# A change to a kernel

A Trainium2 kernel in raw Bass. Each change is traced through the code before it is run; then its result is given, and at the end why.

## The inputs

From the reference program:

~~~python
kernel_name = 'mk_flamingo_gated_d2_seqx_r4_3807a4'
~~~

The reference program's inputs, by name, type and shape:

~~~text
x: float32 [16, 256, 256]
ctx_1024: float32 [16, 256, 256]
g_xattn: float32 [2]
g_ffn: float32 [2]
L0_xattn_Wq: float32 [256, 256]
L0_xattn_bq: float32 [256]
L0_xattn_Wk: float32 [256, 256]
L0_xattn_bk: float32 [256]
L0_xattn_Wv: float32 [256, 256]
L0_xattn_bv: float32 [256]
L0_xattn_Wo: float32 [256, 256]
L0_xattn_bo: float32 [256]
L0_ffn_gate_w: float32 [8, 256]
L0_ffn_w1: float32 [8, 256, 896]
L0_ffn_w2: float32 [8, 896, 256]
L0_ffn_w3: float32 [8, 256, 896]
L1_xattn_Wq: float32 [256, 256]
L1_xattn_bq: float32 [256]
L1_xattn_Wk: float32 [256, 256]
L1_xattn_bk: float32 [256]
L1_xattn_Wv: float32 [256, 256]
L1_xattn_bv: float32 [256]
L1_xattn_Wo: float32 [256, 256]
L1_xattn_bo: float32 [256]
L1_ffn_router_weight: float32 [16, 256]
L1_ffn_e_bias: float32 [16]
L1_ffn_gate_w: float32 [16, 128, 256]
L1_ffn_up_w: float32 [16, 128, 256]
L1_ffn_down_w: float32 [16, 256, 128]
L1_ffn_sh_gate_w: float32 [256, 256]
L1_ffn_sh_up_w: float32 [256, 256]
L1_ffn_sh_down_w: float32 [256, 256]
~~~

## The kernel

This version passes the check below. Parts that the changes do not touch are left out, as marked.

~~~python
import math
from contextlib import ExitStack
import numpy as np
import concourse.bass as bass
from concourse import mybir
F32 = mybir.dt.float32
I32 = mybir.dt.int32
F16 = mybir.dt.float16
U32 = mybir.dt.uint32
ACT = mybir.ActivationFunctionType
ALU = mybir.AluOpType
AX = mybir.AxisListType
P = 128
D = 256
KT = D // P
B, S = 16, 256
# ... lines 17 to 20 left out
RG = NT // RT
# ... lines 22 to 24 left out
G = H // GH
# ... lines 26 to 34 left out
SCALE_GROUPS = ((0, 2), (2, 4), (4, 8), (8, 12), (12, 16))
# ... lines 36 to 40 left out
def flamingo_kernel(nc, a, out):
# ... lines 42 to 59 left out
    psum = nc.alloc_psum_tensor("ps", [P, 8, 512], F32)
# ... lines 61 to 174 left out
    def scale_step(dve, L, group, k):
        first, end = SCALE_GROUPS[group]
        if L or group or k:
            dve.wait_ge(in_scaled, SCALE_STEPS * (len(SCALE_GROUPS) * L + group) + k)
        if k == 0:
            dve.wait_ge(seq_stats, 4 * (B * L + end))
        scale_ops(nc.vector, slice(first * TT, end * TT), k).then_inc(in_scaled, 1)
# ... lines 182 to 222 left out
    def route_take(act, L, q, bank):
# ... lines 224 to 228 left out
        nc.scalar.activation(rows_xT[L][:, :, q % 4 * S:(q % 4 + 1) * S],
                             psum[:, bank, :].rearrange("p (c s) -> p c s", c=KT), ACT.Copy).then_inc(xT_out, 1)
    def route_upper(act, L, q):
# ... lines 232 to 234 left out
        nc.scalar.activation(row_halves[L][:, n % 3, t0:t0 + TT, 0, :], rows_xn[L][:, q % 2, :, :], ACT.Copy)\
# ... lines 236 to 251 left out
        half = RT // TT * E0
# ... lines 253 to 333 left out
        last = pool.memset(qT2[:, :, :, :, DH:SLOT], 0.0)
# ... lines 335 to 338 left out
        last = pool.memset(kT2[:, :, :, DH:DH + 1], 1.0)
# ... lines 340 to 349 left out
    def setup(v, kT2, qT2, half, later):
# ... lines 351 to 359 left out
        bhis = [later["K1"][:, L, 0:3, :] for L in range(2)]
# ... lines 361 to 372 left out
        with nc.Block() as block:
            @block.sync
            def _(sp):
# ... lines 376 to 397 left out
                for first, end in ((2, 8), (8, 16)):
                    sp.dma_start(x[:, first * TT:end * TT, :], x_dram[:, first * TT:end * TT, :]).then_inc(x_loaded[1], 16)
# ... lines 400 to 440 left out
            def _(act):
                A = nc.scalar.activation
                act.wait_ge(consts_loaded, 32)
                A(gate[:, :], graw[:, :], ACT.Tanh).then_inc(gate_set, 1)
                A(ident16[:, :], ident32[:, :], ACT.Copy)
                for L in range(2):
                    bk, bq, bo = layer_weights[L][4:7]
                    act.wait_ge(weights_in[L], WEIGHTS_IN[L])
                    A(breps[L][:, :, :, :], bcols[L][:, :, :].unsqueeze(3).broadcast_to([P, 2, G, P]), ACT.Copy)\
                        .then_inc(b_rep, 1)
                    for i in range(4):
# ... lines 452 to 454 left out
                        if i < 2:
                            for c in range(KT):
                                last = A(dst[:, c], heads16(L, i)[:, c], ACT.Copy)
                            last.then_inc(w_hi, 1)
                        else:
                            A(dst, raw[L][:, i, :, 0:D], ACT.Copy).then_inc(w_hi, 1)
                    act.wait_ge(b_set, 1)
                    act.wait_ge(b_T, L + 1)
                    for i, t in enumerate((bk, bq)):
                        A(by_head(bhis[L][:, i, :]), bias_rows(L, i), ACT.Copy)
                        A(by_head(t[0:1, :]), bias_rows(L, i)[0:1], ACT.Copy)
                    act.wait_ge(bo_sum, L + 1)
                    A(bo[0:1, :], brows[L][0:1, :], ACT.Copy)
                    A(bhis[L][SLOT:SLOT + 1, 2, :], brows[L][SLOT:SLOT + 1, :], ACT.Copy).then_inc(b_hi, 1)
                act.wait_ge(r_T, 1)
                for i, t in enumerate((cos, sin)):
                    A(t[:, :, :], psum[:, 5, i * 2 * P:(i + 1) * 2 * P].rearrange("p (t n) -> p t n", t=TT)[:, :, 0:DH],
                      ACT.Copy)
# ... lines 473 to 508 left out
    E1, K1, NG = 16, 4, 4
# ... lines 510 to 518 left out
    def open_route1():
        for name, shape, dt in (("space", [P, XB1 * ROWS_T + 2 * 2 * WE1], F16), ("halves", [P, 2, RT, 2, D], F16), ("gather_weight", [P, NT, K1], F32),
                                ("routed_row", [P, NT, K1], U32), ("tile_expert", [P, RG, GROUPS1], I32),
# ... lines 522 to 528 left out
                                ("top", [P, RT, 8], F32), ("top_index", [P, RT, 8], U32), ("top_index_f", [P, RT, K1], F32),
                                ("one_hot", [P, RT, K1, E1], F32), ("chosen", [P, RT, E1], F32),
                                ("chosen16", [P, RT, E1], F16), ("picked", [P, RT, K1, E1], F32), ("weight", [P, RT, K1], F32),
                                ("sum", [P, RT], F32), ("positions", [P, RT * E1 + E1], F32), ("begun", [P, E1, RT], F32),
                                ("tiles", [P, E1], F32), ("part", [P, E1, E1], F32), ("end", [P, E1], F32),
                                ("first", [P, E1], F32), ("expert_row", [P, RT, E1], F32), ("row", [P, RT, K1], F32),
                                ("past", [P, TILES1, E1], F32), ("tile_f", [P, TILES1], F32), ("packed", [P, GROUPS1], F32)):
            r1[name] = r1_stack.enter_context(nc.sbuf_tensor("r1_" + name, shape, dt))
# ... lines 537 to 552 left out
    def route1_choose(dve, n, part):
# ... lines 554 to 594 left out
        if part == 4:
            link1(dve, V.tensor_copy(tf[:, :, :], ti[:, :, 0:K1]))
            link1(dve, V.tensor_tensor(oh[:, :, :, :],
                                       r1["iota"][:, :].unsqueeze(1).unsqueeze(1).broadcast_to([P, RT, K1, E1]),
                                       tf[:, :, :].unsqueeze(3).broadcast_to([P, RT, K1, E1]), ALU.is_equal))
            link1(dve, V.tensor_reduce(r1["chosen"][:, :, :], oh[:, :, :, :].rearrange("p t k e -> p t e k"), AX.X, ALU.add))
            V.tensor_copy(r1["chosen16"][:, :, :], r1["chosen"][:, :, :]).then_inc(m1_ready, 1)
    def route1_place(dve, n, part):
        V = nc.vector
        here = slice(n * RT, (n + 1) * RT)
        pos, tiles, end, first, erow = r1["positions"], r1["tiles"], r1["end"], r1["first"], r1["expert_row"]
        pick, oh, tw, den, tef = r1["picked"], r1["one_hot"], r1["weight"], r1["sum"], r1["tile_f"]
        if part == 0:
# ... lines 608 to 613 left out
            link1(dve, V.tensor_reduce(end[:, :], r1["part"][:, :, :], AX.X, ALU.add))
            link1(dve, V.tensor_tensor(first[:, :], end[:, :], tiles[:, :], ALU.subtract))
        if part == 1:
            link1(dve, V.scalar_tensor_tensor(erow[:, :, :], first[:, :].unsqueeze(1).broadcast_to([P, RT, E1]), float(P),
                                              pos[:, 0:RT * E1].rearrange("p (t e) -> p t e", e=E1), ALU.mult, ALU.add))
            link1(dve, V.tensor_tensor(pick[:, :, :, :], oh[:, :, :, :],
                                       erow[:, :, :].unsqueeze(2).broadcast_to([P, RT, K1, E1]), ALU.mult))
            link1(dve, V.tensor_reduce(r1["row"][:, :, :], pick[:, :, :, :], AX.X, ALU.add))
            V.tensor_scalar(r1["routed_row"][:, here, :], r1["row"][:, :, :], -1.0, None, ALU.add).then_inc(rows_ready, 1)
        if part == 2:
            link1(dve, V.tensor_tensor(r1["past"][:, :, :], end[:, :].unsqueeze(1).broadcast_to([P, TILES1, E1]),
                                       r1["tile_no"][:, :].unsqueeze(2).broadcast_to([P, TILES1, E1]), ALU.is_le))
            link1(dve, V.tensor_reduce(tef[:, :], r1["past"][:, :, :], AX.X, ALU.add))
        if part == 3:
# ... lines 628 to 632 left out
            link1(dve, V.tensor_tensor(pick[:, :, :, :], oh[:, :, :, :],
                                       r1["scores"][:, n % 2].unsqueeze(2).broadcast_to([P, RT, K1, E1]), ALU.mult))
            V.tensor_copy(r1["tile_expert"][:, n, :], r1["packed"][:, :]).then_inc(te_ready, 1)
        if part == 4:
# ... lines 637 to 640 left out
            link1(dve, V.tensor_tensor(tw[:, :, :], tw[:, :, :], den[:, :].unsqueeze(2).broadcast_to([P, RT, K1]),
# ... lines 642 to 660 left out
    def take_positions1(act, n, bank):
        if n:
            act.wait_ge(rows_ready, n)
        nc.scalar.activation(r1["positions"][:, :], psum[:, bank, 128:128 + RT * E1 + E1], ACT.Copy).then_inc(pos1_out, 1)
    def route1_scatter(pool, n, j, halves):
        t, k = j // K1, j % K1
# ... lines 667 to 684 left out
    def combine(dve, yb, m, k):
        if k == 0:
            dve.wait_ge(got[m % NB], 64 * (m // NB + 1))
        else:
            dve.wait_ge(combined, 4 * m + 2)
        for t in range(TT):
            xt = x[:, m * TT + t, :]
            nc.vector.scalar_tensor_tensor(xt, yb[:, m % NB, t, k, :], gw[:, m * TT + t, k:k + 1], xt,
                                           ALU.mult, ALU.add).then_inc(combined, 1)
    def attention(L):
# ... lines 695 to 708 left out
        K1 = sb("K1", [P, 4, G, S], F16)
# ... lines 710 to 733 left out
        if not causal_band:
            setup(v, kT2, qT2, half, dict(probs=pr, o=o, ctx=xin, xn=xn, on=on, K1=K1))
# ... lines 736 to 761 left out
        with nc.Block() as block:
            @block.sync
            def _(sp):
# ... lines 765 to 774 left out
                def slots_of_k(m):
                    need(sp, "kh", m)
                    to_slots(m, kT1, K1, "k1")
# ... lines 778 to 829 left out
            def _(pe):
# ... lines 831 to 848 left out
                def scores_and_maxima(i, s):
# ... lines 850 to 870 left out
                    def score(kt, second):
                        q0 = kt * P if causal_band else 0
                        c0 = kt * S
                        for b_, j in enumerate(ja):
                            r = slice(j * SLOT, (j + 1) * SLOT)
                            lhs, rhs = (K2[:, u], Q2[:, :, :]) if second else (K1[:, u], Q1[:, u])
# ... lines 877 to 881 left out
                    def maximum(t):
                        k1_ = (t + 1) * P if causal_band else S
                        c0 = t * P if causal_band else t * S
                        for b_, j in enumerate(jb):
                            r = slice(j * SLOT, (j + 1) * SLOT)
                            last = mm(MX[:, b_, c0:c0 + k1_], Q1[r, w_, g, t * P:(t + 1) * P], K1[r, w_, g, 0:k1_],
# ... lines 888 to 1021 left out
            def _(act):
                A = nc.scalar.activation
                def exp(i, s):
# ... lines 1025 to 1027 left out
                    A(pr[:, g % 2, 2 * jp:2 * jp + 2, :], SC[:, :, 0:SPAN], ACT.Exp,
                      scale=1.0 / math.sqrt(DH)).then_inc(asem["ex"], 1)
                def upper(dst, bank, counter):
                    A(dst, psum[:, bank, :].rearrange("p (c s) -> p c s", c=KT), ACT.Copy).then_inc(asem[counter], 1)
# ... lines 1032 to 1035 left out
                def take(m, k):
                    need(act, "av", m, 2 * k + 1)
                    need(act, "ot", m - 1, 1)
                    A(o[:, 2 * k:2 * k + 2, :], psum[:, 6, :].rearrange("p (g s) -> p g s", g=2), ACT.Copy)\
                     .then_inc(asem["take"], 1)
                bank_of = {b_: psum[:, b_, :].rearrange("p (a d) -> p a d", d=DH) for b_ in (4, 5)}
                def upper_k(m):
                    need(act, "kf" if causal_band else "kp", m)
                    need_slots(act, "k1", m - 1)
                    A(slots_of(kT1).rearrange("p a (u d) -> p a u d", u=2),
                      (heads_of(kf) if causal_band else bank_of[5]).unsqueeze(2).broadcast_to([P, TT * H, 2, DH]),
                      ACT.Copy).then_inc(asem["kh"], 1)
                def upper_q(m):
# ... lines 1049 to 1051 left out
                    A(slots_of(qT2[:, m % 3])[:, :, 0:DH], heads_of(qf) if causal_band else bank_of[4], ACT.Copy)\
                     .then_inc(asem["qdup"], 1)
                    A(slots_of(qT1)[:, :, 0:DH], heads_of(qf) if causal_band else bank_of[4], ACT.Copy)\
                     .then_inc(asem["qh"], 1)
                def norm(m):
                    need(act, "tx", m - 2)
                    group = [first <= m < end for first, end in SCALE_GROUPS].index(True)
                    act.wait_ge(in_scaled, SCALE_STEPS * (len(SCALE_GROUPS) * L + group + 1))
                    for t in range(TT):
                        nt = m * TT + t
                        last = A(xn[:, m % 2, t, :], x[:, nt, :], ACT.Identity, scale=rstd[:, nt:nt + 1],
                                 bias=nmr[:, nt:nt + 1])
                    last.then_inc(asem["xn"], 1)
                def route(i, s):
# ... lines 1066 to 1077 left out
                    if i % 4 == 0 and 0 <= n < 2 and s == 3 and L:
                        act.wait_ge(lg_done, RG + n + 1)
                        A(r1["scores"][:, n % 2, :, :], psum[:, 4, 0:RT * E1].rearrange("p (t e) -> p t e", e=E1), ACT.Exp,
# ... lines 1081 to 1085 left out
                for i in range(-3, B + 2):
                    for s in range(8):
# ... lines 1088 to 1094 left out
                        if s == 0:
# ... lines 1096 to 1099 left out
                            if x2:
                                need(act, "vp", i + 2)
                                need(act, "av", i - 2, 3)
                                A(v[:, (i + 2) % 4].rearrange("p t h r -> p (t h) r")[:, :, 0:DH], bank_of[5],
                                  ACT.Copy).then_inc(asem["vv"], 1)
# ... lines 1105 to 1127 left out
            def _(pool):
# ... lines 1129 to 1141 left out
                def lower_q(m):
                    need(pool, "qh", m)
                    need_slots(pool, "q1", m - 1)
                    first = qT1[:, :, :, :].rearrange("p t h r -> p (t h) r")
                    pool.tensor_tensor(first[:, :, DH:SLOT], qf[:, :, :].rearrange("p t (h d) -> p (t h) d", d=DH),
                                       first[:, :, 0:DH], ALU.subtract).then_inc(asem["ql"], 1)
# ... lines 1148 to 1195 left out
            def _(dve):
# ... lines 1197 to 1257 left out
                for i in range(-3, B + 3):
                    for s in range(8):
# ... lines 1260 to 1307 left out
                        if i in COMBINE_AT[L]:
                            apart = min(4, 8 // len(COMBINE_AT[L][i])) // (2 if i in SCALE_AT[L] else 1)
                            if s // apart < len(COMBINE_AT[L][i]):
                                m, at = COMBINE_AT[L][i][s // apart], s % apart
                                if at == 0 and causal_band:
                                    combine(dve, yb, m, 0)
                                if at == apart // 4 and causal_band:
                                    combine(dve, yb, m, 1)
# ... lines 1316 to 1330 left out
    def moe0():
# ... lines 1332 to 1348 left out
        XB, HB, YB = 3, 4, 2
# ... lines 1350 to 1355 left out
        y = fb("y", [P, YB, CT, D], F32)
# ... lines 1357 to 1363 left out
        GATHERS_BEHIND = {LATE: (0, 6), LATE + 1: (6, 16)}
# ... lines 1365 to 1375 left out
        y_out = sem("m0f_y_out")
        y_sent = [sem(f"m0f_y_sent{u}") for u in range(YB)]
        zeroed = sem("m0f_zeroed")
        LAST = STEPS * FT
        with nc.Block() as block:
# ... lines 1381 to 1417 left out
            def _(pool):
# ... lines 1419 to 1423 left out
                for p in range(STEPS + 1):
# ... lines 1425 to 1436 left out
                    if q >= 0:
                        r0 = ORDER[q][0] * ROWS0 + ORDER[q][1] * CH
                        pool.wait_ge(y_out, q + 1)
                        pool.dma_start(eo[r0:r0 + CH, :].rearrange("(t p) d -> p t d", p=P), y[:, q % YB, :, :])\
                            .then_inc(y_sent[q % YB], 16)
                    if q in GATHERS_BEHIND:
                        first, end = GATHERS_BEHIND[q]
                        for j in range(first, end):
                            if j == 0:
                                pool.wait_ge(w_lo, 6 * E0)
                            if j in (0, 12):
                                for u in range(YB):
                                    done = LATE + j // 12
                                    pool.wait_ge(y_sent[u], 16 * len(range(u, done + 1, YB)))
                            pool.wait_ge(h_done, (q + 1) * FT + 5 + 2 * (j - first) // 3)
                            gather(pool, early, j // 4, j // 2 % 2, j % 2, (LATE + 1 + j // 12) * CH)
                for u in range(YB):
                    pool.wait_ge(y_sent[u], 16 * (STEPS // YB))
                pool.wait_ge(zeroed, 16 * RG * PIECES)
            @block.tensor
            def _(pe):
# ... lines 1458 to 1475 left out
                def down(v):
# ... lines 1477 to 1481 left out
                    if f_ == 0 and q >= 2:
                        pe.wait_ge(y_out, q - 1)
# ... lines 1484 to 1504 left out
            def _(act):
                A = nc.scalar.activation
                def weights(e, i):
# ... lines 1508 to 1511 left out
                    A(wh[:, e % 2, 0, m, cols], wl[:, m, cols], ACT.Copy).then_inc(w_hi, 1)
# ... lines 1513 to 1525 left out
                def split_next_layer(e):
# ... lines 1527 to 1529 left out
                    A(eh[:, e % 2, 0, :], el[:, e % 2, :], ACT.Copy).then_inc(e_hi, 1)
                for v in range(LAST):
# ... lines 1532 to 1536 left out
                    A(hsb[:, v % 2, :], psum[:, v % HB, 0:CH], ACT.Silu).then_inc(s_done, 1)
# ... lines 1538 to 1540 left out
                    A(hT[:, 0, v % FT, :], hp[:, v % 2, :], ACT.Copy).then_inc(hh, 1)
# ... lines 1542 to 1544 left out
            def _(dve):
# ... lines 1546 to 1551 left out
                def take(q):
                    dve.wait_ge(d_done, (q + 1) * FT)
                    if q >= YB:
                        dve.wait_ge(y_sent[q % YB], 16 * (q // YB))
                    bank = 4 + 2 * (q % 2)
                    V.tensor_copy(y[:, q % YB, :, :], psum[:, bank:bank + CT, 0:D]).then_inc(y_out, 1)
# ... lines 1558 to 1564 left out
                for v in range(LAST):
# ... lines 1566 to 1581 left out
                    for first, m in COMBINE_IN.items():
                        if first <= v < first + 2:
                            combine(dve, early, m, v - first)
                        if v == first + 2:
                            row_stats(dve, 1, m)
                        if v == first + 3:
# ... lines 1588 to 1595 left out
        r0_stack.close()
    def moe1():
        WE = WE1
        CH = QT * P
        TILES = TILES1
        ROWS = ROUTED
        GROUPS = GROUPS1
        NR = RG * GROUPS
        JA, JB = 2, 6
        L0, U0 = JA, 2 * JA
        L1, U1 = L0 + NR, U0 + NR
        XB, YB, GB = XB1, 3, 4
        eo = [nc.dram_tensor(f"routed_out{b}", (ROWS, D), F32, kind="Internal").ap() for b in range(RG)]
        stack = ExitStack()
        def sb(name, shape, dt):
            return stack.enter_context(nc.sbuf_tensor("m1_" + name, shape, dt))
        wh, ws = sb("w_halves", [P, 2, E1, WE], F16), shared_weights()
        last_halves = sb("x_halves", [P, RT, 2, D], F16)
        gw, rows, te = r1["gather_weight"], r1["routed_row"], r1["tile_expert"]
        def halves(n):
            return r1["halves"][:, n % 2] if n < 3 else last_halves[:, :, :, :]
        hsb = sb("silu", [P, 2, CH], F32)
        hp = sb("hidden", [P, 2, CH], F32)
        hm = sb("hidden_halves", [P, 2, 2, CH], F16)
        hT = sb("hiddenT", [P, 2, 2, CH], F16)
        xd = sb("rowsT", [P, 2, 2 * KT, CH], F16)
        y = sb("y", [P, YB, QT, D], F32)
        with nc.sbuf_tensor("m1_xn", [P, RT, D], F32) as xn, nc.sbuf_tensor("m1_xT32", [P, KT, RT * P], F32) as xT:
            pass
        yb = sb("gathered", [P, GB, K1, D], F32)
        w_in = w1_in
        xn_ready, xT_done, xT_out = sem("m1_xn_ready"), sem("m1_xT_done"), sem("m1_xT_out")
        x_hi, x_lo = sem("m1_x_hi"), sem("m1_x_lo")
        lg_done, pos_done = sem("m1_logits_done"), sem("m1_positions")
        xp_done, xp_out = sem("m1_rows_turned"), sem("m1_rowsT_out")
        t_done, t_out = sem("m1_hidden_turned"), sem("m1_hiddenT_out")
        y_done, y_out, used = sem("m1_y_done"), sem("m1_y_out"), sem("m1_combined")
        y_sent = [sem(f"m1_y_sent{u}") for u in range(YB)]
        stored = sem("stored")
        H0 = CHUNKS0 * FT0
        X0 = [16 * 2 * len(range(u, CHUNKS0, XB)) for u in range(XB)]
        GOT0 = 64 * (B // NB)
        SCALED = 2 * PAIR_STEPS * (B // 2)
        PIECES_AT = {2: -3, 3: 7}
        PER_GROUP = 4
        PACED = (("scatter", 1, 0, 8, 32), ("scatter", 2, 9, 0, 32), ("gather", 0, 17, 0, 8), ("scatter", 3, 19, 0, 32),
                 ("gather", 0, 27, 8, 32), ("gather", 1, 33, 0, 32), ("gather", 2, 41, 0, 28))
        PAIR_AT = {20: 0, 30: 1, 32: 2, 34: 3, 36: 4, 38: 5, 40: 6, 42: 7, 44: 8, 46: 9, 48: 10}
        COMBINE_BEHIND = {1: 11, 3: 12, 4: 13, 5: 14}
        turned = psum[:, 4, :].bitcast(F16)
        def rows_turned(l, half):
# ... lines 1647 to 1652 stand in the diff
            return 2 * j + i if j < JA else U1 + 2 * (j - JA) + i
        def last_unit(l):
            return 2 * l + 1 if l < L0 else U0 + l - L0 if l < L1 else U1 + 2 * (l - L1) + 1
        def gate_and_up(q):
            pair = psum[:, 2 * (q % 2):2 * (q % 2) + 2, :]
            return tuple(pair[:, m, :].rearrange("p (t f) -> p t f", t=QT) for m in range(2))
        def half_gate_and_up(n):
            parts = psum[:, n % 3, :].rearrange("p (t m f) -> p t m f", t=2, m=2)
            return parts[:, :, 0, :], parts[:, :, 1, :]
        def half_of(t, half):
            return t[:, half * 2 * P:(half + 1) * 2 * P].rearrange("p (t f) -> p t f", t=2)
        def by_tile(t):
            return t.rearrange("p (t f) -> p t f", t=QT)
        with nc.Block() as block:
            @block.sync
            def _(sp):
                def load(r):
                    sp.wait_ge(xp_done, 2 * (L0 + r - XB + 1))
                    if r % GROUPS == 0:
                        sp.wait_ge(sent1[r // GROUPS], RT * K1 * 16)
                    load_routed_rows(sp, r)
                def store(r):
                    sp.wait_ge(y_out, 2 * (L0 + r + 1))
                    r0 = r % GROUPS * CH
                    sp.dma_start(eo[r // GROUPS][r0:r0 + CH, :].rearrange("(t p) d -> p t d", p=P), y[:, r % YB, :, :])\
                      .then_inc(y_sent[r % YB], 16)
                def finish(b):
                    sp.wait_ge(used, RT * K1 * (b + 1))
                    sp.wait_ge(y_out, 2 * (place_of_job(2 * b + 1) + 1))
                    sp.dma_start(out_dram[:, b * RT:(b + 1) * RT, :], x[:, b * RT:(b + 1) * RT, :]).then_inc(stored, 16)
                LAG = XB + 3
                for c in range(4):
                    sp.dma_start(wh[:, :, c * 4:(c + 1) * 4, :], w16[:, :, c * 4:(c + 1) * 4, :]).then_inc(w_in[1], 16)
                for r in range(XB, NR + LAG):
                    if r < NR:
                        load(r)
                    if r >= LAG:
                        store(r - LAG)
                    if r == 42:
                        finish(0)
                for b in range(1, RG):
                    finish(b)
                sp.wait_ge(stored, 16 * RG)
            @block.gpsimd
            def _(pool):
                def scatter(b, first, end):
                    if first == 0:
                        pool.wait_ge(rows_ready, b + 1)
                        pool.wait_ge(x_lo, 2 * (b - 1))
                    for j in range(first, end):
                        route1_scatter(pool, b, j, halves(b))
                def gather(b, first, end):
                    if b == 0 and first == 0:
                        pool.wait_ge(x_lo, 4)
                        pool.wait_ge(lg_done, 2)
                    if first == 0:
                        for u in range(YB):
                            pool.wait_ge(y_sent[u], 16 * (b + 1) * GROUPS // YB)
                    for j in range(first, end):
                        t, k = j // K1, j % K1
                        nt = b * RT + t
                        if nt >= GB and k == 0:
                            pool.wait_ge(used, 2 * K1 * ((nt - GB) // 2 + 1))
# ... lines 1716 to 1720 left out
                OPS = RT * K1
                for r in range(NR):
                    for half in range(2):
                        pool.wait_ge(xp_done, 2 * (L0 + r + 1) + half + 1)
                        for what, b, begin, first, end in PACED:
                            j = first + (r - begin) * PER_GROUP + half * (PER_GROUP // 2)
                            if begin <= r and j < end:
                                what_of = scatter if what == "scatter" else gather
                                what_of(b, j, min(j + PER_GROUP // 2, end))
# ... lines 1730 to 1732 left out
            def _(pe):
# ... lines 1734 to 1756 left out
                def turn_rows(l, half):
                    if l >= L1 + JB:
                        return
                    if l < L0 or l >= L1:
                        j = l if l < L0 else JA + l - L1
                        if half == 0 and j >= 4:
                            pe.wait_ge(x_lo, j - 3)
                        tile = [halves(j // 2)[:, j % 2 * QT + t, :, :].rearrange("p s d -> p (s d)") for t in range(QT)]
                    else:
                        r = l - L0
                        if half == 0:
                            pe.wait_ge(x_in[r % XB], X0[r % XB] + 16 * (r // XB + 1))
                        tile = [rows_of(r)[:, t, :] for t in range(QT)]
                    if L0 < l <= L1:
                        if half and l == L0 + 1:
                            pe.wait_ge(g_done, H0 + through(U0 - 1))
                        else:
                            pe.wait_ge(xp_out, 2 * (l - 1) + (1 if l == L0 + 1 else half) + 1)
                    elif l == L1 + 1 and half == 0:
                        pe.wait_ge(xp_out, 2 * (l - 1) + 1)
                    elif l or half:
                        pe.wait_ge(xp_out, 2 * l + half)
                    for t in range(2):
                        for k in range(2 * KT):
                            last = tr(rows_turned(l, half)[:, (2 * k + t) * P:(2 * k + t + 1) * P],
                                      tile[2 * half + t][:, k * P:(k + 1) * P], ident16[:, :])
                    last.then_inc(xp_done, 1)
                def shared_hidden(j, i):
                    q, l = unit_of_job(j, i), place_of_job(j)
                    pe.wait_ge(xp_out, 2 * (l + 1))
                    pe.wait_ge(w_in[0], 16)
                    if q >= U1 + 2 or 2 <= q < U0:
                        pe.wait_ge(g_done, H0 + through(q - 2))
                    elif q >= U1:
                        pe.wait_ge(g_done, H0 + through(U1 - 1) - 1 + i)
                    for m in range(2):
                        k = 0
                        for d_ in range(KT):
                            for ws_, xs_ in ((0, 0), (0, 1), (1, 0)):
                                w0 = (m * KT + d_) * P
                                last = mm(psum[:, 2 * i + m, :], ws[:, ws_, i, w0:w0 + P],
                                          xd[:, l % 2, xs_ * KT + d_, :], start=k == 0, stop=k == 5)
                                k += 1
                    last.then_inc(h_done, 1)
                def down(l, products):
                    for half in range(2):
                        if l:
                            pe.wait_ge(y_out, 2 * l - 1 + half)
                        for t in (2 * half, 2 * half + 1):
                            k, total = 0, 3 * len(products)
                            for u, experts in products:
                                for hs_, ws_ in ((0, 0), (0, 1), (1, 0)):
                                    w2 = ws[:, ws_, experts[t], 2 * KT * P:WE] if isinstance(experts[t], int) else \
                                        wh[:, ws_, bass.ds(experts[t], 1), 2 * KT * P:WE].rearrange("p a n -> p (a n)")
# ... lines 1811 to 1817 stand in the diff
                def experts_of(r):
                    if r % GROUPS == 0 and r // GROUPS >= 2:
                        pe.wait_ge(te_ready, r // GROUPS + 1)
                    packed = pe.value_load(te[0:1, r // GROUPS, r % GROUPS:r % GROUPS + 1])
                    return [pe.snap((packed >> (4 * t)) & (E1 - 1)) for t in range(QT)]
                def routed_hidden(r, half, experts):
                    l, n = L0 + r, 2 * r + half
                    pe.wait_ge(xp_out, 2 * l + half + 1)
                    pe.wait_ge(g_done, H0 + U0 + n - 2 if n >= 3 else H0 + U0 - 1 + n // 2)
                    for t in (2 * half, 2 * half + 1):
                        k = 0
                        for d_ in range(KT):
                            for xs_, ws_ in ((0, 0), (0, 1), (1, 0)):
                                both = wh[:, ws_, bass.ds(experts[t], 1), 0:2 * KT * P]\
                                    .rearrange("p a (m c n) -> p (a m) c n", m=2, c=KT)[:, :, d_, :]
                                last = mm(psum[:, n % 3, t % 2 * 2 * P:(t % 2 + 1) * 2 * P],
                                          xd[:, l % 2, xs_ * KT + d_, t * P:(t + 1) * P], both,
                                          start=k == 0, stop=k == 5)
                                k += 1
                    last.then_inc(h_done, 1)
                def turn(r):
                    pe.wait_ge(hl, H0 + U0 + r + 1)
                    bank4_free()
                    in_bank4.append((t_out, r + 1))
                    for half in range(2):
                        for t in range(QT):
                            last = tr(turned[:, (half * QT + t) * P:(half * QT + t + 1) * P],
                                      hm[:, r % 2, half, t * P:(t + 1) * P], ident16[:, :])
                    last.then_inc(t_done, 1)
                def routed_down(r, experts):
                    pe.wait_ge(t_out, r + 1)
                    down(L0 + r, [(r % 2, experts)])
                def routing_piece(r):
                    for n, r0 in PIECES_AT.items():
                        if 1 <= r - r0 <= 4:
                            round_of_xT(n, r - r0 - 1)
                        if r - r0 == 5:
                            router_logits(n)
                        if r - r0 == 8:
                            positions(n)
                turn_rows(0, 0)
                turn_rows(0, 1)
                turn_rows(1, 0)
                shared_hidden(0, 0)
                turn_rows(1, 1)
                shared_hidden(0, 1)
                routing_piece(-2)
                shared_hidden(1, 0)
                routing_piece(-1)
                turn_rows(L0, 0)
                shared_hidden(1, 1)
                turn_rows(L0, 1)
                shared_down(0)
                shared_down(1)
                pe.wait_ge(w_in[1], 64)
                experts = {0: experts_of(0)}
                for r in range(NR):
# ... lines 1875 to 1886 stand in the diff
                shared_hidden(JA, 0)
                turn(NR - 1)
                routed_down(NR - 2, experts[NR - 2])
                turn_rows(L1 + 1, 1)
                routed_down(NR - 1, experts[NR - 1])
                shared_hidden(JA, 1)
                turn_rows(L1 + 2, 0)
                shared_hidden(JA + 1, 0)
                turn_rows(L1 + 2, 1)
                shared_hidden(JA + 1, 1)
                shared_down(JA)
                for j in range(JA + 2, JA + JB):
                    turn_rows(place_of_job(j) + 1, 0)
                    shared_hidden(j, 0)
                    turn_rows(place_of_job(j) + 1, 1)
                    shared_hidden(j, 1)
                    shared_down(j - 1)
                shared_down(JA + JB - 1)
            @block.scalar
            def _(act):
                A = nc.scalar.activation
                def normalise(n, half):
                    if half == 0:
                        act.wait_ge(scaled, SCALED - (3 - n) * 2 * PAIR_STEPS)
                    if n == 3:
                        act.wait_ge(xT_done, 2 * half + 2)
                        act.wait_ge(x_lo, half + 1)
                    for t in range(half * QT, (half + 1) * QT):
                        nt = n * RT + t
                        last = A(xn[:, t, :], x[:, nt, :], ACT.Identity, scale=rstd[:, nt:nt + 1], bias=nmr[:, nt:nt + 1])
                    last.then_inc(xn_ready, 1)
                def take(n, k):
                    half, c = k // 2, k % 2
                    if n > 2:
                        act.wait_ge(lg_done, 1)
                    act.wait_ge(xT_done, 4 * (n - 2) + k + 1)
                    A(xT[:, c, half * CH:(half + 1) * CH], psum[:, 4, :], ACT.Copy).then_inc(xT_out, 1)
                def upper(n, half):
                    t0 = half * QT
                    if n == 2:
                        act.wait_ge(sent1[0], RT * K1 * 16)
                    act.wait_ge(xn_ready, 2 * (n - 2) + half + 1)
                    A(halves(n)[:, t0:t0 + QT, 0, :], xn[:, t0:t0 + QT, :], ACT.Copy).then_inc(x_hi, 1)
                def score(n):
                    act.wait_ge(lg_done, n - 1)
                    A(r1["scores"][:, n % 2, :, :], psum[:, 4, 0:RT * E1].rearrange("p (t e) -> p t e", e=E1),
                      ACT.Sigmoid).then_inc(sg_ready, 1)
                def take_positions(n):
                    act.wait_ge(pos_done, n - 1)
                    take_positions1(act, n, 4)
                def take_rows(l, half):
                    if l >= L1 + JB:
                        return
                    act.wait_ge(xp_done, 2 * l + half + 1)
                    if l >= 2:
                        act.wait_ge(h_done, H0 + through(last_unit(l - 2)) - (L0 <= l - 2 < L1 and half == 0))
                    A(xd[:, l % 2, :, half * 2 * P:(half + 1) * 2 * P],
                      rows_turned(l, half).rearrange("p (k s) -> p k s", k=2 * KT), ACT.Copy).then_inc(xp_out, 1)
                def silu(q):
                    act.wait_ge(h_done, H0 + through(q))
                    if q >= 2:
                        act.wait_ge(g_done, H0 + through(q - 2))
                    A(by_tile(hsb[:, q % 2, :]), gate_and_up(q)[0], ACT.Silu).then_inc(s_done, 1)
                def half_silu(r, half):
                    q, n = U0 + r, 2 * r + half
                    act.wait_ge(h_done, H0 + U0 + n + 1)
# ... lines 1953 to 1964 stand in the diff
                            take(n, r - r0 - 1)
                        if r - r0 == 5:
                            score(n)
                        if r - r0 == 8:
                            take_positions(n)
                def routing_behind(r):
                    for n, r0 in PIECES_AT.items():
                        if 0 <= r - r0 <= 1:
                            normalise(n, r - r0)
                        if 2 <= r - r0 <= 3:
                            upper(n, r - r0 - 2)
                take_rows(0, 0)
                take_rows(0, 1)
                take_rows(1, 0)
                silu(0)
                take_rows(1, 1)
                silu(1)
                routing_behind(-3)
                routing_behind(-2)
                silu(2)
                routing_before(-2)
                routing_behind(-1)
                take_rows(L0, 0)
                silu(3)
                routing_before(-1)
                take_rows(L0, 1)
                for r in range(NR):
# ... lines 1992 to 2001 stand in the diff
                evict(NR - 2)
                take_rows(L1 + 1, 1)
                evict(NR - 1)
                silu(U1 + 1)
                take_rows(L1 + 2, 0)
                take_rows(L1 + 2, 1)
                for j in range(1, JB):
                    q = U1 + 2 * j
                    silu(q)
                    take_rows(L1 + j + 2, 0)
                    silu(q + 1)
                    take_rows(L1 + j + 2, 1)
            @block.vector
            def _(dve):
                V = nc.vector
                def lower(n, half):
                    t0 = half * QT
                    dve.wait_ge(x_hi, 2 * (n - 2) + half + 1)
                    V.tensor_tensor(halves(n)[:, t0:t0 + QT, 1, :], xn[:, t0:t0 + QT, :], halves(n)[:, t0:t0 + QT, 0, :],
                                    ALU.subtract).then_inc(x_lo, 1)
                def product(q):
                    dve.wait_ge(s_done, H0 + through(q))
                    if q >= 2:
                        dve.wait_ge(hl, H0 + q - 1)
                    V.tensor_tensor(by_tile(hp[:, q % 2, :]), gate_and_up(q)[1], by_tile(hsb[:, q % 2, :]), ALU.mult)\
                     .then_inc(g_done, 1)
                def half_product(r, half):
                    q, n = U0 + r, 2 * r + half
                    dve.wait_ge(s_done, H0 + U0 + n + 1)
                    dve.wait_ge(hl, H0 + q - 1)
                    V.tensor_tensor(half_of(hp[:, q % 2, :], half), half_gate_and_up(n)[1], half_of(hsb[:, q % 2, :], half),
                                    ALU.mult).then_inc(g_done, 1)
                def split_hidden(q):
                    dst = hm if U0 <= q < U1 else hT
                    dve.wait_ge(g_done, H0 + through(q))
                    if U0 + 2 <= q < U1:
                        dve.wait_ge(t_done, q - U0 - 1)
# ... lines 2039 to 2058 stand in the diff
                                                   ALU.mult, ALU.add).then_inc(used, 1)
                        dve.wait_ge(used, 2 * K1 * pair + 2 * (k + 1))
# ... lines 2061 to 2067 stand in the diff
                                                          gate[:, 3:4], x[:, nt, :], ALU.mult, ALU.add)
                        last.then_inc(y_out, 1)
                    dve.wait_ge(y_out, 2 * (l + 1))
                def products_of_job(j):
                    product(unit_of_job(j, 0))
                    product(unit_of_job(j, 1))
                def split_hidden_of_job(j):
                    split_hidden(unit_of_job(j, 0))
                    split_hidden(unit_of_job(j, 1))
                def routing_piece(r):
                    for n, r0 in PIECES_AT.items():
                        if 3 <= r - r0 <= 4:
                            lower(n, r - r0 - 3)
                        if r - r0 == 6:
                            route1_choose(dve, n, 0)
                            route1_choose(dve, n, 1)
                        if r - r0 == 7:
                            route1_choose(dve, n, 2)
                            route1_choose(dve, n, 3)
                            route1_choose(dve, n, 4)
                        if r - r0 == 9:
                            route1_place(dve, n, 0)
                            route1_place(dve, n, 1)
                        if r - r0 == 10:
                            route1_place(dve, n, 2)
                        if r - r0 == 11:
                            route1_place(dve, n, 3)
                            route1_place(dve, n, 4)
                products_of_job(0)
                split_hidden_of_job(0)
                products_of_job(1)
                add_job(0)
# ... lines 2100 to 2115 stand in the diff
                for j in range(JA + 1, JA + JB):
                    products_of_job(j)
                    add_job(j - 1)
                    split_hidden_of_job(j)
                    if j - JA in COMBINE_BEHIND:
                        combine(COMBINE_BEHIND[j - JA])
                add_job(JA + JB - 1)
                combine(15)
        stack.close()
    attention(0)
    moe0()
    open_route1()
    attention(1)
    moe1()
def _slots(w):
    w = w.reshape(KT, P, G, GH, 1, DH)
    w = np.broadcast_to(w, (KT, P, G, GH, SLOT // DH, DH))
    return np.ascontiguousarray(w.reshape(KT, P, G * P).transpose(1, 0, 2))
def _rows(w):
    return np.ascontiguousarray(w.reshape(-1, P, *w.shape[1:]).swapaxes(0, 1))
def _constants():
    c = {"ident": np.eye(P, dtype=np.float32)}
    r = np.arange(P) % SLOT
    c["hi_rows"] = np.stack([-(r >= DH).astype(np.float32), (r < DH).astype(np.float32)], 1)
    exact = -math.sqrt(DH) * math.log(2.0)
    soft = np.float16(exact)
    rest = np.float16(float(soft) - exact)
    a_, b_ = np.arange(P)[:, None], np.arange(P)[None, :]
    masks = np.zeros((2, P, 4, P), np.float16)
    masks[0, :, 0] = np.where(a_ > b_, soft, rest)
    off = np.float16(-60000.0)
    masks[1, :, 0] = np.where(a_ > b_, off, 0)
    masks[1, :, 1] = np.where(a_ < b_, off, 0)
    masks[1, :, 2] = masks[1, :, 0].T
    masks[1, :, 3] = masks[1, :, 1].T
    k2 = np.zeros((2, GH, SLOT, GH, G, S), np.float16)
    mrows = np.zeros((2, P, TT, G, GH, SLOT), np.float32)
    for j in range(GH):
        k2[:, j, DH, j] = 0.5
        k2[0, j, DH + 1, j, :, P:] = soft
        k2[0, j, DH + 2, j, :, :P] = rest
    mrows[0, :, 0, :, :, DH + 1] = 1.0
    mrows[0, :, 1, :, :, DH + 2] = 1.0
    for L in range(2):
        c[f"L{L}_masks"] = masks[L]
        c[f"L{L}_k2rows"] = k2[L].reshape(P, GH, G, S)
        c[f"L{L}_mrows"] = mrows[L].reshape(P, TT, G, P)
    half = DH // 2
    inv = np.float32(1.0) / np.float32(10000.0) ** (np.arange(half, dtype=np.float32) / np.float32(half))
    ang = np.arange(S, dtype=np.float32)[:, None] * inv[None, :]
    c["iota"] = np.broadcast_to(np.arange(16, dtype=np.float32), (P, 16))
# ... lines 2167 to 2201 left out
def kernel(**inputs):
# ... lines 2203 to 2211 left out
    return r.results[0]["out_x"]
~~~

## The check

Each version is built for the chip and then run in the instruction-level simulator with its race detector on. The run must end, and the outputs must be finite and agree with the reference within bounds. A version can fail by a data race, a semaphore race, a deadlock, NaN or inf, wrong values, a read of memory that it has not written, or a refusal by the build. The simulator fills memory that was never written with NaN and refuses most reads of bytes that still belong to an earlier tile.

## Change 1, to the kernel above

~~~diff
--- before.py
+++ after.py
@@ -1647,6 +1647,8 @@
             return psum[:, 3 if half and L0 < l <= L1 else 5, :].bitcast(F16)
         def through(q):
             return q + 1 if q < U0 else U0 + 2 * (q - U0 + 1) if q < U1 else U0 + 2 * NR + q - U1 + 1
+        def results(l, half):
+            return 2 * l + half + 1 if l < L0 else 2 * L0 + l - L0 + 1 if l < L1 else 2 * L0 + NR + 2 * (l - L1) + half + 1
         def place_of_job(j):
             return j if j < JA else L1 + j - JA
         def unit_of_job(j, i):
@@ -1811,7 +1813,8 @@
                                     last = mm(psum[:, 6 + half, (t % 2) * D:(t % 2 + 1) * D],
                                               hT[:, u, hs_, t * P:(t + 1) * P], w2, start=k == 0, stop=k == total - 1)
                                     k += 1
-                        last.then_inc(y_done, 1)
+                        if half or not L0 <= l < L1:
+                            last.then_inc(y_done, 1)
                 def shared_down(j):
                     pe.wait_ge(hl, H0 + unit_of_job(j, 1) + 1)
                     down(place_of_job(j), [(i, [i] * QT) for i in range(2)])
@@ -1875,12 +1878,12 @@
                     turn_rows(L0 + r + 1, 0)
                     routed_hidden(r, 0, experts[r])
                     routing_piece(r)
-                    if r >= 2:
-                        routed_down(r - 2, experts.pop(r - 2))
                     turn_rows(L0 + r + 1, 1)
                     routed_hidden(r, 1, experts[r])
                     if r + 1 < NR:
                         experts[r + 1] = experts_of(r + 1)
+                    if r >= 2:
+                        routed_down(r - 2, experts.pop(r - 2))
                     if r >= 1:
                         turn(r - 1)
                 turn_rows(L1 + 1, 0)
@@ -1953,12 +1956,10 @@
                     act.wait_ge(g_done, H0 + U0 + n - 3 if r >= 2 else H0 + q - 1)
                     A(half_of(hsb[:, q % 2, :], half), half_gate_and_up(n)[0], ACT.Silu).then_inc(s_done, 1)
                 def evict(r):
-                    for half in range(2):
-                        act.wait_ge(y_done, 2 * (L0 + r) + half + 1)
-                        if half == 0 and r >= YB:
-                            act.wait_ge(y_sent[r % YB], 16 * (r // YB))
-                        A(y[:, r % YB, 2 * half:2 * half + 2, :],
-                          psum[:, 6 + half, :].rearrange("p (t d) -> p t d", d=D), ACT.Copy).then_inc(y_out, 1)
+                    act.wait_ge(y_done, results(L0 + r, 1))
+                    if r >= YB:
+                        act.wait_ge(y_sent[r % YB], 16 * (r // YB))
+                    A(y[:, r % YB, :, :].rearrange("p (h t) d -> p h (t d)", h=2), psum[:, 6:8, :], ACT.Copy).then_inc(y_out, 2)
                 def routing_before(r):
                     for n, r0 in PIECES_AT.items():
                         if 1 <= r - r0 <= 4:
@@ -1992,10 +1993,10 @@
                     take_rows(L0 + r + 1, 0)
                     half_silu(r, 0)
                     routing_before(r)
+                    take_rows(L0 + r + 1, 1)
+                    half_silu(r, 1)
                     if r >= 2:
                         evict(r - 2)
-                    take_rows(L0 + r + 1, 1)
-                    half_silu(r, 1)
                     routing_behind(r)
                 take_rows(L1 + 1, 0)
                 silu(U1)
@@ -2039,20 +2040,20 @@
                     if q < U0 or q >= U1:
                         l = q // 2 if q < U0 else L1 + (q - U1) // 2
                         if l:
-                            dve.wait_ge(y_done, 2 * l)
+                            dve.wait_ge(y_done, results(l - 1, 1))
                     V.tensor_copy(dst[:, q % 2, 0, :], hp[:, q % 2, :]).then_inc(hh, 1)
                     dve.wait_ge(hh, H0 + q + 1)
                     V.tensor_tensor(dst[:, q % 2, 1, :], hp[:, q % 2, :], dst[:, q % 2, 0, :], ALU.subtract)\
                      .then_inc(hl, 1)
                 def take_turned(r):
                     dve.wait_ge(t_done, r + 1)
-                    dve.wait_ge(y_done, 2 * max(L0, L0 + r - 1))
+                    dve.wait_ge(y_done, results(max(L0 - 1, L0 + r - 2), 1))
                     V.tensor_copy(hT[:, r % 2, :, :], turned.rearrange("p (s n) -> p s n", s=2)).then_inc(t_out, 1)
-                def combine(pair):
+                def combine(pair, first=0, end=K1):
                     for t in range(2):
                         nt = 2 * pair + t
                         dve.wait_ge(got[nt % GB], GOT0 + 16 * K1 * (nt // GB + 1))
-                    for k in range(K1):
+                    for k in range(first, end):
                         for t in range(2):
                             nt = 2 * pair + t
                             V.scalar_tensor_tensor(x[:, nt, :], yb[:, nt % GB, k, :], gw[:, nt, k:k + 1], x[:, nt, :],
@@ -2061,7 +2062,7 @@
                 def add_job(j):
                     l = place_of_job(j)
                     for half in range(2):
-                        dve.wait_ge(y_done, 2 * l + half + 1)
+                        dve.wait_ge(y_done, results(l, half))
                         for t in (2 * half, 2 * half + 1):
                             nt = j * QT + t
                             last = V.scalar_tensor_tensor(x[:, nt, :], psum[:, 6 + half, (t % 2) * D:(t % 2 + 1) * D],
@@ -2100,16 +2101,18 @@
                 split_hidden_of_job(1)
                 add_job(1)
                 for r in range(NR + 1):
-                    if r >= 2:
-                        take_turned(r - 2)
                     if r:
                         half_product(r - 1, 1)
                         split_hidden(U0 + r - 1)
+                    if r >= 2:
+                        take_turned(r - 2)
                     if r < NR:
                         half_product(r, 0)
                     routing_piece(r)
                     if r in PAIR_AT:
-                        combine(PAIR_AT[r])
+                        combine(PAIR_AT[r], 0, K1 // 2)
+                    if r - 1 in PAIR_AT:
+                        combine(PAIR_AT[r - 1], K1 // 2, K1)
                 take_turned(NR - 1)
                 products_of_job(JA)
                 split_hidden_of_job(JA)
~~~

### Trace

1. The diff, in order.
 - A new `results(l, half)` maps places to `y_done` counts.
 - `down` increments `y_done` once for a routed place and twice for a shared one.
 - PE moves `routed_down(r - 2)` behind `routed_hidden(r, 1)`.
 - `evict` becomes one ACT copy of PSUM banks 6 and 7 into `y[:, r % YB]`, adding 2 to `y_out`.
 - ACT moves `evict(r - 2)` behind `half_silu(r, 1)`.
 - The DVE waits in `split_hidden`, `take_turned` and `add_job` use `results`.
 - `combine` takes a k range.
 - The DVE loop moves `take_turned` behind `split_hidden` and splits each paced combine over trips r and r+1, touching `x`, `yb`, `gw` and `used`.

2. Sizes. B=16, S=256 and P=128 give NT=32. `OPS = RT * K1` with scatter ranges ending at 32 and K1=4 gives RT=8 and RG=4. L0=2 and L1=2+NR.

3. Does `results` match the increments? Place 0 gives 1, 2 and place 1 gives 3, 4. Place 2 gives 4+0+1=5, and place L1-1 gives 4+NR. Place L1 gives NR+5 and NR+6. `down` adds 2, 2, then 1 per routed place, then 2 per shared place. The counts agree throughout.

4. Do the buffer guards survive? In `take_turned`, r=0 and r=1 wait for `results(1, 1)`=4, both early shared downs. At r=2 the wait is `results(2, 1)`=5, which is routed down 0, the last reader of `hT[:, 0]`. In `split_hidden`, the first late shared unit waits for `results(L1-1, 1)`=4+NR, the last routed down. Each is the same event as before.

5. Is dropping the half-0 increment safe for bank 6? The Trainium skill's page on TensorE says that MATMULs complete in program order, so the increment on half 1 covers both banks. `down(l)` waits for `y_out` 2l-1 and then 2l. `evict` lifts `y_out` from 2(l-1) to 2l at once, after reading both banks, so neither wait passes early.

6. Is the evict operand legal? Source `psum[:, 6:8, :]` is [128, 2, 512] in fp32. Destination [128, 4, 256] becomes [128, 2, 512], with the same element order. ScalarE may read PSUM and write SBUF. The increment of 2 is a different matter: the skill's overview says compute semaphores increment by 1, while no printed line shows the builder refusing a 2. This remains a small doubt.

7. Can the reorder deadlock? Take trip r=10.
 - PE's `routed_down(8)` needs `t_out`≥9, from DVE `take_turned(8)` in trip 10.
 - That now follows `half_product(9, 1)` and `split_hidden(U0+9)`. These need `h_done` and `s_done` of (9, 1), produced in PE and ACT trip 9.
 - `split_hidden(U0+9)` also needs `t_done`≥8, which is `turn(7)` in PE trip 8.
 - ACT's `evict(8)` follows `half_silu(10, 1)`, whose matmuls now precede `routed_down(8)`.
 - PE's `routing_piece(10)` may need bank 4 free, hence `t_out`≥9. The same DVE chain supplies it, using only trip 9 work.
 No cycle appears. The body of `bank4_free` is left out, but the order of bank-4 users on PE is unchanged.

8. Are `hm` and `hp` still guarded? `half_product` waits for `hl` H0+q-1, the split of unit q-2. The routed `split_hidden` waits for `t_done` q-U0-1, the turn of the previous user of that `hm` slot. Both guards are position-independent, so they hold in the new order.

9. Does every paced combine run both halves? The loop is `for r in range(NR + 1)`, so r goes from 0 to NR. First trip: `20 in PAIR_AT` runs pair 0 with k=0,1, and r=21 runs k=2,3. Middle: r=34 runs pair 3 with k=0,1, and r=35 runs k=2,3. The keys 30 to 48 are two apart, so halves never interleave wrongly. Last key: `48: 10` needs r=49 for k=2,3. Is there a trip 49?

10. The value of NR. The definition of GROUPS1 is left out, but its effects are printed. The passing code reaches key 48, so NR≥48. NR=4·GROUPS. The worst padding is 4096 routed rows per group, 32 tiles, plus up to 15 partial tiles over 16 experts, which four-tile groups round to 48 tiles, or 12 groups. `16 * (b + 1) * GROUPS // YB` with YB=3 also fits 12. `("gather", 2, 41, 0, 28)` advances 4 per trip, and 28 is exactly trips 41 to 47, stopping at NR=48 short of 32. All of these give NR=48.

11. Follow it to the end. The DVE loop ends at r=48, which runs `combine(10, 0, 2)`. The printed lines after the loop are `take_turned(NR - 1)`, `products_of_job(JA)`, `split_hidden_of_job(JA)` and then the job loop. None runs pair 10 with k=2,3. In passing code pair 10 completed in trip 48.

12. Count `used`. Pairs 0 to 9 give 80, and the first half of pair 10 makes 84. At j=JA+1, `COMBINE_BEHIND[1]`=11 calls `combine(11)`. Its k=0 adds two, giving 86. Then `dve.wait_ge(used, 2 * K1 * pair + 2 * (k + 1))` asks for 8·11+2=90. DVE is the only engine that increments `used`, and it stands at this wait, so 90 is never reached.

13. What follows from that? DVE stops before `add_job(JA+1)`, so `y_out` stalls. SP's `finish(2)` wants `used`≥96 and also never passes. The values for tiles 20 and 21 would be wrong too, but the wait comes first and the output is never completed.

14. Forecast. The `y_done` renumbering, the reorder and the merged evict close. The dropped second half of pair 10 is certain on every schedule with NR=48, and it shows as DVE waiting for ever at `used`≥90. The residual doubts are the unseen GROUPS1 and the increment of 2. A hang is expected.

Verdict before the run: it deadlocks (chance of passing: 4 in 100).

### Result

The version deadlocked.

~~~text
DeadlockException: Deadlock detected!
simulate(): machine quiescent with 46 timeline(s) still parked — deadlock:
  core 0 I-25274: parked on SemWait { wait: SyncWait { sync_type: semaphore, id: 244, ant_name: Some("m1_y_out"), wait_mode: sem_ge_imm, wait_value: Some(104), wait_reg: None }, receive_overhead_ns: 0 }
  core 0 I-26000: parked on SemWait { wait: SyncWait { sync_type: semaphore, id: 245, ant_name: Some("m1_combined"), wait_mode: sem_ge_imm, wait_value: Some(88), wait_reg: None }, receive_overhead_ns: 8 }
  core 0 I-37738: parked on SemWait { wait: SyncWait { sync_type: semaphore, id: 216, ant_name: Some("f_gated"), wait_mode: sem_ge_imm, wait_value: Some(385), wait_reg: None }, receive_overhead_ns: 29 }
~~~

## Trying a fix

Steps 9 to 12 found this. `m1_combined` >= 88 fits the Pool's `gather` at tile 24, stopped at 84; `m1_y_out` >= 104 fits `finish(1)`. Key 48 equals NR, so pair 10 has no following trip and must finish within trip 48, as it did before.

~~~diff
--- before.py
+++ after.py
@@ -2111,5 +2111,5 @@
                     routing_piece(r)
                     if r in PAIR_AT:
-                        combine(PAIR_AT[r], 0, K1 // 2)
+                        combine(PAIR_AT[r], 0, K1 // 2 if r < NR else K1)
                     if r - 1 in PAIR_AT:
                         combine(PAIR_AT[r - 1], K1 // 2, K1)
~~~

Trip 48 now runs all four k of pair 10, so `used` reaches 88, the Pool can gather tile 24, and `combine(11)` can pass 90. Tiles 20 and 21 were already gathered for the half that ran, so no new wait on the Pool arises. The other pairs stay split. The remaining risk is a race or a fault in the late jobs or the merged `evict` that the hang hid; the counts traced for both close, so a pass is likely. Chance of passing: 88 in 100.

The patched version passed the check.

The pass bears out that the missing second half of pair 10 was the fault. "must finish within trip 48" is too strict: by the code all four k have to run before `combine(11)`, and trip 48 is one place for them. The patch cures the fault but gives up the split of pair 10; a second half behind the loop, before `combine(11)`, could keep it. "stopped at 84" is short: by the code `combine(11)` then adds 2, giving 86. The gather of tile 24 rests on left-out lines. The patched version was not run on a chip.

## Why change 1 failed

The rule comes from the code: a wait needs its semaphore to reach the value that it names, and DVE alone increments `used`. Work that a loop defers by one trip therefore has to stand before the first later wait on the same engine that counts it. The original protected this by running each pair whole with `combine(PAIR_AT[r])`. A chip would hang too, since these waits are in the program.

The trace in hindsight. Steps 9 to 12 decided it, and they hold. Step 10 derived NR without the definition of GROUPS1, which is left out; the parked `y_out` value, read as the wait of `finish(1)`, confirms it. Step 13 is incomplete: SP parks earlier than `finish(2)`, and Pool's wait was not traced. The patched version keeps the increment of 2 on `y_out`, the `y_done` renumbering and the reorder, so the build and simulator accept them together. The `bank4_free` body in step 7 was left out, and that pass shows no hang there.

To carry over. When work in a loop is split so that its second part runs one trip later, check that the second part of the last scheduled key still runs, in a following trip or behind the loop, and recount the semaphore that later waits expect.
